# A change to a kernel

A Trainium2 kernel in Tile. Each change is traced through the code before it is run; then its result is given, and at the end why.

## The inputs

The reference program's inputs, by name, type and shape:

~~~text
x: float32 [8, 512, 256]
ctx_1024: float32 [8, 64, 256]
mask_BxSxS2_ik1: int32 [8, 512, 64]
L0_attn_W_q: float32 [256, 256]
L0_attn_W_k: float32 [256, 256]
L0_attn_W_v: float32 [256, 256]
L0_attn_W_o: float32 [256, 256]
L0_attn_W_down_kv: float32 [256, 64]
L0_attn_W_up_k: float32 [64, 256]
L0_attn_W_up_v: float32 [64, 256]
L0_ffn_W_exp: float32 [256, 1024]
L0_ffn_b_exp: float32 [1024]
L0_ffn_up_weights: float32 [10, 512, 2, 2]
L0_ffn_up_bias: float32 [1024]
L0_ffn_down_weights: float32 [10, 512, 2, 2]
L0_ffn_W_con: float32 [1024, 256]
L0_ffn_b_con: float32 [256]
L0_ffn_down_bias: float32 [256]
L1_attn_wq: float32 [1024, 256]
L1_attn_w_kv_down: float32 [128, 256]
L1_attn_w_k_up: float32 [1024, 128]
L1_attn_w_v_up: float32 [1024, 128]
L1_attn_wo: float32 [256, 1024]
L1_xattn_Wq1: float32 [256, 512]
L1_xattn_Wk1: float32 [256, 512]
L1_xattn_Wv1: float32 [256, 512]
L1_xattn_Wk2: float32 [256, 512]
L1_xattn_Wv2: float32 [256, 512]
L1_xattn_Wo: float32 [512, 256]
L1_xattn_bo: float32 [256]
L1_ffn_gamma: float32 [256]
L1_ffn_beta: float32 [256]
L1_ffn_router_w: float32 [8, 256]
L1_ffn_W1: float32 [8, 256, 1024]
L1_ffn_W2: float32 [8, 1024, 256]
~~~

## The kernel

This version passes the check below. Parts that the changes do not touch are left out, as marked.

~~~python
from contextlib import ExitStack, contextmanager
from functools import partial
import numpy as np
import concourse.bass as bass
import concourse.tile as tile
from concourse import mybir
from concourse._compat import with_exitstack
from concourse.masks import make_identity
F32 = mybir.dt.float32
I32 = mybir.dt.int32
AF = mybir.ActivationFunctionType
ALU = mybir.AluOpType
AX = mybir.AxisListType
PSUM = bass.MemoryType.PSUM
P = 128
S = 512
D = 256
S2 = 64
NT = S // P
KC = D // P
NEG = -1.0e30
LN_EPS = 1e-5
PE = mybir.EngineType.PE
SLOT = 2048
TILES = 2
def _pipeline(units, stages, later=None, pieces=1):
    units = list(units)
    stages = [s if isinstance(s, tuple) else (k, s) for k, s in enumerate(stages)]
    for step in range(len(units) + max(k for k, _ in stages)):
        for k, stage in stages:
            if 0 <= step - k < len(units):
                stage(*units[step - k])
        for _ in range(pieces):
            if later:
                later.pop(0)()
    while later:
        later.pop(0)()
@with_exitstack
def decoder_kernel(ctx: ExitStack, tc: tile.TileContext, a: dict, out: bass.AP):
    nc = tc.nc
    NB = a["x"].shape[0]
    NE = a["mo_w1"].shape[0]
    REGION = NB * S
    ETILES = REGION // P
    DOUBLES, SINGLES = 2 * REGION // (TILES * P), NE - 1
    EARLY = 2 * (REGION - S) // (TILES * P) - (NE - 1)
    ROW = D + NE + 1
    pe, act, dve, pool, sp = nc.tensor, nc.scalar, nc.vector, nc.gpsimd, nc.sync
    const = ctx.enter_context(tc.tile_pool(name="const", bufs=1))
    ring = ctx.enter_context(tc.tile_pool(name="ring", bufs=8))
    work = ctx.enter_context(tc.tile_pool(name="work", bufs=2))
    pp = {}
    @contextmanager
    def psum(name, s, t, o):
        pool_of = partial(tc.tile_pool, space=PSUM, reuse_waits="tile")
        with (
            pool_of(name=f"ps_s{name}", bufs=s) as pp["s"],
            pool_of(name=f"ps_t{name}", bufs=t) as pp["t"],
            pool_of(name=f"ps_o{name}", bufs=o) as pp["o"],
        ):
            pp["one"] = o == 1
            yield
    def phase(name):
        return tc.tile_pool(name=name, bufs=2, side="right", reuse_waits="tile")
    def slot(name):
        return ring.tile([P, SLOT], F32, tag="slot", name=name)
    def s_tile(name):
        return pp["s"].tile([P, 2, 512], F32, tag="s", name=name)
    def t_tile(name):
        return pp["t"].tile([P, 4, P], F32, tag="t", name=name)
    def o_tile(name):
        return pp["o"].tile([P, 512], F32, tag="o", name=name)
    def u_tile(name):
        return t_tile(name).rearrange("p i n -> p (i n)") if pp["one"] else o_tile(name)
    n_evac = [0]
    def evac(dst, src):
        n_evac[0] += 1
        if n_evac[0] % 2:
            dve.tensor_copy(dst, src)
        else:
            act.copy(dst, src)
    ident = const.tile([P, P], F32, name="ident")
    make_identity(nc, ident)
    mhalf = const.tile([P, NT], F32, name="mhalf")
    pool.memset(mhalf, -0.5)
    one = const.tile([1, 1], F32, name="one")
    pool.memset(one, 1.0)
    row16 = const.tile([P, 4], F32, name="row16")
    pool.memset(row16, 0.0)
    pool.affine_select(
        out=row16, in_=row16, compare_op=ALU.not_equal, fill=1.0, base=-16, pattern=[[-32, 4]], channel_multiplier=1
    )
    aug = const.tile([P, 1], F32, name="aug")
    dve.tensor_reduce(aug, row16, AX.X, ALU.add)
    noaug = const.tile([P, 1], F32, name="noaug")
    dve.tensor_scalar(noaug, aug, -1.0, 1.0, ALU.mult, ALU.add)
    xs = [const.tile([P, NT, D], F32, name=f"x{b}") for b in range(NB)]
    def load_x(b):
        sp.dma_start(out=xs[b], in_=a["x"][b].rearrange("(i p) d -> p i d", p=P))
    load_x(0)
    def rows(w):
        return w.rearrange("(c p) n -> p c n", p=P)
# ... lines 103 to 112 left out
    wo0 = const.tile([P, KC, D], F32, name="wo0")
# ... lines 114 to 133 left out
    upb = const.tile([P, 8], F32, name="upb")
    sp.dma_start(out=upb, in_=a["ff_upb"].rearrange("(c p) -> p c", p=P))
    dnb = const.tile([P, D], F32, name="dnb")
    dnb2 = work.tile([P, D], F32, tag="r", name="dnb2", bufs=1)
    sp.dma_start(out=dnb, in_=a["ff_bcon"].partition_broadcast(P))
    sp.dma_start(out=dnb2, in_=a["ff_dbias"].partition_broadcast(P))
    pool.tensor_tensor(dnb, dnb, dnb2, ALU.add)
    bo1 = const.tile([P, D], F32, name="bo1")
    sp.dma_start(out=bo1, in_=a["xa_bo"].partition_broadcast(P))
    ctxT = const.tile([P, KC, NB * S2], F32, name="ctxT")
    sp.dma_start(out=ctxT, in_=rows(a["ctxT"]))
    small = const.tile([P, 16], F32, name="small")
    sp.dma_start(out=small, in_=a["small"])
    hmask, rev = small[:, 0:8], small[:, 8:16]
    def transposed(dst, src, width=D):
        for c in range(width // P):
            t = t_tile("tT")
            for i in range(NT):
                pe.transpose(t[:, i, :], src[:, i, c * P : (c + 1) * P], ident)
            evac(dst[:, c, :], t.rearrange("p i n -> p (i n)"))
    def x_transposed(b):
        xT = work.tile([P, KC, S], F32, tag="xT", name="xT")
        transposed(xT, xs[b])
        return xT
    def normed(dst, r, on_act=False, then=None):
        st = work.tile([P, NT, 6], F32, tag="st", name="st")
        mv = work.tile([P, NT, 2], F32, tag="mv", name="mv")
        ve = work.tile([P, NT], F32, tag="ve", name="ve")
        rs = work.tile([P, NT], F32, tag="rs", name="rs")
        for i in range(NT):
            dve.bn_stats(st[:, i, :], r[:, i, :])
            dve.bn_aggr(mv[:, i, :], st[:, i, :])
        dve.tensor_scalar(ve, mv[:, :, 1], LN_EPS, None, ALU.add)
        pool.tensor_tensor(rs, ve, mhalf, ALU.pow)
        def scaling(held=lambda instruction: instruction):
            if on_act:
                dve.scalar_tensor_tensor(ve, mv[:, :, 0], -1.0, rs, ALU.mult, ALU.mult)
            for i in range(NT):
                if on_act:
                    held(
                        act.activation(dst[:, i, :], r[:, i, :], AF.Identity, bias=ve[:, i : i + 1], scale=rs[:, i : i + 1])
                    )
                    continue
                dve.tensor_scalar(
                    dst[:, i, :], r[:, i, :], mv[:, i, 0:1], rs[:, i : i + 1], ALU.subtract, ALU.mult
                )
        if then is None:
            scaling()
        else:
            then.append(scaling)
    def r_tile():
        return work.tile([P, NT, D], F32, tag="r", name="r", bufs=1)
    def project_and_norm(b, lhs, w, n, plus, later=None):
        r = r_tile()
        def piece(i2):
# ... lines 189 to 200 left out
            if i2 == NT // 2 - 1:
                normed(xs[b], r)
        for i2 in range(NT // 2):
            if later is None:
                piece(i2)
            else:
                later.append(partial(piece, i2))
    def p_tile(n=S, bufs=3):
        return ph.tile([P, 2, n], F32, tag="p", name="p", bufs=bufs)
    def pt_tile(bufs=2):
        return ph.tile([P, 2, NT, P], F32, tag="pt", name="pt", bufs=bufs)
    def col(name, n):
        return work.tile([P, n], F32, tag=name, name=name, bufs=4)
    def masked_softmax(s, p, m, n, scale, sums, at):
        nm = col("nm", 2)
        for j in range(2):
            dve.tensor_tensor_reduce(
                out=p[:, j, 0:n],
                in0=s[:, j, 0:n],
                in1=m,
                scale=-scale,
                scalar=3.0e38,
                op0=ALU.add,
# ... lines 224 to 226 left out
        for j in range(2):
            act.activation(
                p[:, j, 0:n], p[:, j, 0:n], AF.Exp,
                bias=nm[:, j : j + 1], scale=-1.0, accum_out=sums[:, at + j : at + j + 1],
            )
    def probs_transposed(p, pt, n):
        for j in range(2):
            t = t_tile("tP")
            for k in range(n):
                pe.transpose(t[:, k, :], p[:, j, k * P : (k + 1) * P], ident)
            evac(pt[j], t[:, 0:n, :])
    def butterfly_ops(bfly, bias_row, ahead=4):
        def in_turn(*operands):
            tc.keep_in_program_order(pool.tensor_tensor(*operands))
        def coef(name, k, at, rows_):
            w = bfly.tile([P, 512], F32, tag="coef", name="coef", bufs=ahead + 1)
            sp.dma_start(out=w[0:rows_], in_=a[name][k, at].partition_broadcast(rows_))
            return w
        def stage(name, k, ys, cross):
# ... lines 246 to 248 left out
            for y, rows_, n in ys:
                v = y.rearrange("p c (k two s) -> p c k two s", two=2, s=stride)
                va, vb = [[v[:, c, :, j, :] for c in range(n)] for j in range(2)]
                def temp(name):
                    t = bfly.tile([P, KC, 512], F32, tag=name, name=name, bufs=1)
                    return [t[0:rows_, c].rearrange("p (k s) -> p k s", s=stride) for c in range(n)]
                def scaled_by(dst, src, w, rows_=rows_):
                    in_turn(dst, src, w[0:rows_].rearrange("p (k s) -> p k s", s=stride), ALU.mult)
                t1, t2 = temp("bt1"), temp("bt2")
                for at, dst, src in ((to_a, t1, vb), (to_b, t2, va), (0, va, va), (3, vb, vb)):
                    for c in range(n):
                        yield partial(coef, name, k, at, rows_) if c == 0 else None, partial(scaled_by, dst[c], src[c]), True
                    if at in (0, 3):
                        for c in range(n):
                            yield None, partial(in_turn, src[c], src[c], (t1 if at == 0 else t2)[c], ALU.add), False
        def stages():
            row = bias_row.unsqueeze(1)
            for k in range(10):
                yield from stage("ff_upw", k, ((wup, P, KC), (row, 1, 1)), (1, 2))
            for k in reversed(range(10)):
                yield from stage("ff_dnw", k, ((wdnT, P, KC),), (2, 1))
        waiting, coefs, last = [], 0, None
        for fetch, run, mult in stages():
            waiting.append((fetch and fetch(), run, mult))
            coefs += fetch is not None
            while coefs == ahead:
                w, run, mult = waiting.pop(0)
                if w is not None:
# ... lines 277 to 283 left out
    live = {}
    def qk_tiles():
        q = ph.tile([P, S], F32, tag="q", name="q")
        k = ph.tile([P, S], F32, tag="k", name="k")
        return q, k
    def l0_prepare(b):
        def turn(c):
            if c == 0:
                live["xT", b] = work.tile([P, KC, S], F32, tag="xT", name="xT")
            t = t_tile("tT")
            for i in range(NT):
                pe.transpose(t[:, i, :], xs[b][:, i, c * P : (c + 1) * P], ident)
            act.copy(live["xT", b][:, c, :], t.rearrange("p i n -> p (i n)"))
        def latent():
            xT = live["xT", b]
            latT = work.tile([P, S], F32, tag="lat", name="lat")
            o = t_tile("o_lat").rearrange("p i n -> p (i n)")
            for k in range(KC):
                pe.matmul(o[0:64, :], lhsT=wlat[:, k, :], rhs=xT[:, k, :], start=(k == 0), stop=(k == KC - 1))
            act.copy(latT[0:64, :], o[0:64, :])
            live["lat", b] = latT
        def values():
# ... lines 306 to 308 left out
            for t in range(NT):
# ... lines 310 to 315 left out
                )
            act.copy(
                v[:, :, 0:272].rearrange("p i (h n) -> p i h n", n=17)[:, :, :, 0:16],
                s.rearrange("p j (i h n) -> p (j i) h n", i=2, n=16),
            )
        return [partial(turn, 0), partial(turn, 1), latent, values]
    def l0_project(b, g):
        xT, latT = live["xT", b], live["lat", b]
        q, k = qk_tiles()
        s = s_tile("s_qk")
        for c in range(KC):
            pe.matmul(s[:, 0, :], lhsT=wq0[:, c, g * P : (g + 1) * P], rhs=xT[:, c, :], start=(c == 0), stop=(c == KC - 1))
        pe.matmul(s[:, 1, :], lhsT=wupk[:, g * P : (g + 1) * P], rhs=latT[0:64, :], start=True, stop=True)
        act.copy(q, s[:, 0, :])
        act.activation(k, s[:, 1, :], AF.Identity, bias=aug)
        live["qk", b, g] = q, k
        live["mx", b, g] = col("mx", 16).rearrange("p (i j) -> p i j", i=NT)
        live["diag", b, g] = diags[g % 2]
    def l0_maxima(b, g, i):
# ... lines 335 to 337 left out
        for pair in range(2):
# ... lines 339 to 344 left out
            for j in range(2):
                h = 2 * pair + j
                dve.tensor_tensor_reduce(
                    out=scored[:, h, :],
                    in0=s[:, j, :],
                    in1=decay[:, i, :],
                    scale=1.0,
                    scalar=-3.0e38,
                    op0=ALU.mult,
# ... lines 354 to 366 left out
    def l0_shift(b, g):
        q, k = live.pop(("qk", b, g))
        mx = live.pop(("mx", b, g))
        dve.tensor_reduce(
            mneg.rearrange("p i (j r) -> p i j r", r=32)[:, :, :, 16], mx.unsqueeze(3), AX.X, ALU.max, negate=True
        )
        t = t_tile("tM")
# ... lines 374 to 377 left out
        for name, x, tab in (("kr", k, rise), ("kf", k, fall), ("qf", q, fall), ("qr", q, rise)):
            t = ph.tile([P, S], F32, tag=name, name=name)
            pool.tensor_tensor(t, x, tab, ALU.mult)
            made.append(t)
        live["st", b, g] = made
    def l0_probs(b, g, kt):
# ... lines 384 to 397 left out
        for s in s2:
            pt = ph.tile([P, 2, S], F32, tag="pt", name="pt", bufs=3)
            tc.keep_in_program_order(act.activation(pt, s, AF.Exp, scale=1.0 / 16.0))
            pts.append(pt)
        live["pt", b, g, kt] = pts
    def l0_values(b, g, kt):
        pts = live.pop(("pt", b, g, kt))
        if kt == 0:
            live["o", b, g] = o_tile("o_pv")
# ... lines 407 to 416 left out
        if kt == NT - 1:
            oT = ph.tile([P, S], F32, tag="oT", name="oT", bufs=1)
            act.copy(oT, live.pop(("o", b, g)))
            live["oT", b, g] = oT
            del live["st", b, g], live["diag", b, g]
    def l0_finish(b, g):
        if g == 0:
            live["att", b] = work.tile([P, NT, D], F32, tag="att", name="att")
# ... lines 425 to 437 left out
    def l0_output(b):
        made = {}
        def turn(c):
            if c == 0:
                if b == NB - 1:
                    made["aT"] = work.tile([P, KC, S], F32, tag="xT", name="aT")
                else:
                    made["aT"] = ph.tile([P, KC, S], F32, tag="aT", name="aT", bufs=1)
            aT = made["aT"]
            t = t_tile("tT")
            for i in range(NT):
                pe.transpose(t[:, i, :], live["att", b][:, i, c * P : (c + 1) * P], ident)
            act.copy(aT[:, c, :], t.rearrange("p i n -> p (i n)"))
        def product(i2):
            if i2 == 0:
# ... lines 453 to 455 left out
            for j in range(2):
                i = 2 * i2 + j
                for c in range(KC):
                    pe.matmul(
                        o[:, j, :], lhsT=aT[:, c, i * P : (i + 1) * P], rhs=wo0[:, c, :], start=(c == 0), stop=(c == KC - 1)
                    )
            dve.tensor_tensor(r[:, 2 * i2 : 2 * i2 + 2, :], o, xs[b][:, 2 * i2 : 2 * i2 + 2, :], ALU.add)
            if i2 == 1:
                normed(xs[b], r, on_act=True, then=None if b == NB - 1 else scalings)
        return [partial(turn, 0), partial(turn, 1), partial(product, 0), partial(product, 1)]
    with tc.tile_pool(name="bfly", bufs=1, side="right") as bfly, phase("l0_self") as ph, psum("a", 3, 1, 1):
        vaug = [ph.tile([P, NT, 288], F32, name=f"vaug{n}", bufs=1) for n in range(2)]
        mneg = ph.tile([P, NT, P], F32, name="mneg", bufs=1)
        pool.memset(mneg, 0.0)
        for n in range(2):
            pool.memset(vaug[n], 1.0)
        scored = slot("scored").rearrange("p (h n) -> p h n", h=4)
        diags = [slot(f"diag{i}").rearrange("p (i h n) -> p i h n", i=NT, h=4) for i in range(2)]
        bias_row = bfly.tile([1, 1024], F32, name="bias_row")
# ... lines 475 to 477 left out
        later, scalings = [], []
        with tc.manual_schedule(engines={PE}):
            turn0, turn1, latent, values = l0_prepare(0)
            turn0()
# ... lines 482 to 484 left out
            for c in range(KC):
                for k in range(KC):
# ... lines 487 to 492 left out
                    )
            act.copy(wlat.rearrange("p c n -> p (c n)"), o[:, 0 : KC * 64])
            latent()
            l0_project(*units[0])
            between = [values, partial(l0_project, *units[1])]
            for i in range(NT):
                l0_maxima(*units[0], i)
# ... lines 500 to 505 left out
        for n, (b, g) in enumerate(units):
            maxima = [(*units[n + 2], i) for i in range(NT)] if n + 2 < len(units) else []
            if n == 0:
                maxima = [(*units[1], i) for i in range(2, NT)] + maxima
            if g == 0 and b + 1 < NB:
                later.extend(l0_prepare(b + 1))
            for kt in range(NT):
# ... lines 513 to 515 left out
                elif n:
                    l0_values(*units[n - 1], NT - 1)
                for _ in range(-(-len(maxima) // (NT - kt))):
                    l0_maxima(*maxima.pop(0))
                if kt == 1 and n + 1 < len(units):
                    l0_shift(*units[n + 1])
                if kt == 1:
                    if scalings:
                        scalings.pop(0)(tc.keep_in_program_order)
                elif kt == 2:
                    if n:
# ... lines 527 to 529 left out
                else:
                    if kt and n + 3 < len(units):
                        l0_project(*units[n + 3])
                    if later:
# ... lines 534 to 546 left out
        for f in range(8):
            pe.matmul(o[:, f : f + 1], lhsT=bias_row[0:1, f * P : (f + 1) * P], rhs=one, start=True, stop=True)
        dve.tensor_tensor(upb, o[:, 0:8], upb, ALU.add)
    ctx.enter_context(psum("b", 2, 3, 1))
# ... lines 551 to 558 left out
    def weights_of_layer_1():
        sp.dma_start(out=wqT, in_=rows(a["at_wqT"]))
        sp.dma_start(out=wkdT, in_=rows(a["at_wkdT"]))
        sp.dma_start(out=wkuT, in_=a["at_wkuT"])
        sp.dma_start(out=wvuT, in_=a["at_wvuT"])
        sp.dma_start(out=cs[:, 0, :], in_=a["rope"][0])
        for h in range(0, P, 32):
            sp.dma_start(out=cs[h : h + 32, 1, :], in_=a["rope"][1][h ^ 32 : (h ^ 32) + 32, :])
        sp.dma_start(out=causal, in_=a["causal"])
    def nothing(*_):
        pass
    def turned_x(b):
        xT = work.tile([P, KC, S], F32, tag="xT", name="xT")
        for c in range(KC):
            t = t_tile("tT")
            for i in range(NT):
                pe.transpose(t[:, i, :], xs[b][:, i, c * P : (c + 1) * P], ident)
            act.copy(xT[:, c, :], t.rearrange("p i n -> p (i n)"))
        return xT
    def l0x_keys(b):
        bd = ph.tile([P, KC, 8, S2], F32, tag="bd", name="bd")
        for c in range(KC):
            pool.tensor_tensor(
                bd[:, c],
                ctxT[:, c, b * S2 : (b + 1) * S2].unsqueeze(1).to_broadcast([P, 8, S2]),
                hmask.unsqueeze(2).to_broadcast([P, 8, S2]),
                ALU.mult,
            )
        mi = ph.tile([P, NT, S2], I32, tag="mi", name="mi")
        sp.dma_start(out=mi, in_=a["mask"][b].rearrange("(i p) k -> p i k", p=P))
        bias = ph.tile([P, NT, S2], F32, tag="bias", name="bias")
        dve.tensor_scalar(bias, mi, 1.0, 4.0e9, ALU.subtract, ALU.mult)
        live["bd", b], live["bias", b] = bd, bias
    def l0x_scores(b, i):
        xT, bd, bias = live["xT", b], live["bd", b], live["bias", b]
        if i == 0:
            live["sums", b] = ph.tile([P, NT, 16], F32, tag="sums", name="sums")
        ss = [s_tile("s_xs") for _ in range(2)]
        for c in range(KC):
            for r in range(4):
                quarter = slice(32 * r, 32 * r + 32)
                pe.matmul(
                    ss[r // 2][:, r % 2, c * P : (c + 1) * P],
                    lhsT=xT[quarter, c, i * P : (i + 1) * P],
                    rhs=bd[quarter, c, 2 * r : 2 * r + 2].rearrange("p h k -> p (h k)"),
                    start=True,
                    stop=True,
                )
        p = ph.tile([P, 16, S2], F32, tag="p", name="p")
        mx = col("mx16", 16)
        for j, s in enumerate(ss):
            dve.tensor_tensor(
                p[:, 8 * j : 8 * j + 8].rearrange("p (r h) k -> p r h k", r=2),
                s[:, :, 0 : 2 * P].rearrange("p r (h k) -> p r h k", k=S2),
                bias[:, i, :].unsqueeze(1).unsqueeze(1).to_broadcast([P, 2, 4, S2]),
                ALU.add,
            )
        dve.tensor_reduce(mx, p, AX.X, ALU.max)
        pool.tensor_tensor(p, p, mx.unsqueeze(2).to_broadcast([P, 16, S2]), ALU.subtract)
        act.activation(p, p, AF.Exp, scale=0.25)
        dve.tensor_reduce(live["sums", b][:, i, :], p, AX.X, ALU.add)
        live["p", b, i] = p
    def l0x_transposes(b, i):
        pf = live.pop(("p", b, i)).rearrange("p h k -> p (h k)")
        if i == 0:
            live["pt", b] = ph.tile([P, 8, S], F32, tag="pt", name="pt", bufs=1)
        pt = live["pt", b]
        for c in range(2):
            t = t_tile("tP")
            for h in range(4):
                pe.transpose(t[:, h, :], pf[:, (4 * c + h) * P : (4 * c + h + 1) * P], ident)
            act.copy(pt[:, 4 * c : 4 * c + 4, i * P : (i + 1) * P], t)
    def l0x_values(b):
        pt = live.pop(("pt", b))
        s = s_tile("s_xpv")
        for c in range(KC):
            for r in range(4):
                pe.matmul(
                    s[32 * r : 32 * r + 32, c, :],
                    lhsT=v2[b % 2][:, 4 * c + r, :],
                    rhs=pt[:, 2 * r + c, :],
                    start=True,
                    stop=True,
                )
        oT = ph.tile([P, KC, S], F32, tag="oT", name="oT", bufs=1)
        for c in range(KC):
            act.copy(oT[:, c, :], s[:, c, :])
        live["oT", b] = oT
        if b + 2 < NB:
            l0x_context(b + 2)
    def l0x_context(b):
        for j in range(2):
            sp.dma_start(
                out=v2[b % 2][64 * j : 64 * (j + 1), :, 16 * j : 16 * (j + 1)],
                in_=a["ctx"][b * S2 : (b + 1) * S2, :].rearrange("k (h two n) -> k h two n", two=2, n=16)[:, :, j, :],
            )
    def l0x_back(b):
        oT, sums = live.pop(("oT", b)), live.pop(("sums", b))
        rsum = ph.tile([P, NT, 16], F32, tag="rsum16", name="rsum16")
        for i in range(NT):
            dve.reciprocal(
                rsum[:, i, :].rearrange("p (c r e) -> p c r e", c=KC, r=4),
                sums[:, i, :].rearrange("p (r c e) -> p c r e", c=KC, r=4),
            )
        rx = ph.tile([P, NT, D], F32, tag="rx", name="rx", bufs=1)
        for i2 in range(2):
            t = t_tile("tO")
            for j in range(2):
                i = 2 * i2 + j
                for c in range(KC):
                    pe.transpose(t[:, 2 * j + c, :], oT[:, c, i * P : (i + 1) * P], ident)
            two = slice(2 * i2, 2 * i2 + 2)
            dve.tensor_tensor(
                rx[:, two, :].rearrange("p i (h n) -> p (i h) n", n=16),
                t.rearrange("p i (h n) -> p (i h) n", n=16),
                rsum[:, two, :].rearrange("p i h -> p (i h)").unsqueeze(2).to_broadcast([P, 32, 16]),
                ALU.mult,
            )
            dve.tensor_tensor(rx[:, two, :], rx[:, two, :], xs[b][:, two, :], ALU.add)
        normed(xs[b], rx, on_act=True, then=backs)
    ups, downs, backs, ends = [], [], [], []
    def ffn(b):
        xT = turned_x(b)
        gs = gates[b % 2]
        made = {}
        xb = work.tile([P, NT, D], F32, tag="att", name="xb")
        pool.tensor_tensor(xb, xs[b], dnb.unsqueeze(1).to_broadcast([P, NT, D]), ALU.add)
        def up(f2):
            s = s_tile("s_h")
            for j in range(2):
                f = 2 * f2 + j
                for c in range(KC):
                    pe.matmul(
                        s[:, j, :],
                        lhsT=wup[:, c, f * P : (f + 1) * P],
                        rhs=xT[:, c, :],
                        start=(c == 0),
                        stop=(c == KC - 1),
                    )
            for j in range(2):
                f = 2 * f2 + j
                act.activation(gs[f], s[:, j, :], AF.Gelu, bias=upb[:, f : f + 1])
        def down(n):
            if n == 0:
                made["r"] = r_tile()
            r = made["r"]
            i, half = n // 2, n % 2
            i2, j = i // 2, i % 2
            if j == 0 and half == 0:
                made["o"] = (t_tile("o_out").rearrange("p i n -> p (i n)") if i2 else o_tile("o_out")).rearrange(
                    "p (i n) -> p i n", i=2
                )
            for f in range(4 * half, 4 * half + 4):
                pe.matmul(
                    made["o"][:, j, :],
                    lhsT=gs[f][:, i * P : (i + 1) * P],
                    rhs=wdn[:, f, :],
                    start=(f == 0),
                    stop=(f == 7),
                )
            if j == 0 or half == 0:
                return
            two = slice(2 * i2, 2 * i2 + 2)
            dve.tensor_tensor(r[:, two, :], made["o"], xb[:, two, :], ALU.add)
            if i2 == 1:
                normed(xs[b], r, on_act=True, then=ends)
        ups.extend(partial(up, f2) for f2 in range(4))
        waiting.append([partial(down, n) for n in range(2 * NT)])
    waiting = []
    with phase("l0_context_ffn") as ph, tc.manual_schedule(engines={PE}):
        v2 = [ph.tile([P, 8, 32], F32, name=f"v2{n}", bufs=1) for n in range(2)]
        for n in range(2):
            pool.memset(v2[n], 0.0)
            l0x_context(n)
        l0x_keys(0)
        live["xT", 0] = turned_x(0)
        more = [slot(f"gate{n}") for n in range(2)]
        few = ph.tile([P, 8, S], F32, name="few", bufs=1)
        gates = [
            [few[:, f, :] for f in range(8)],
            [more[f // 4][:, f % 4 * S : (f % 4 + 1) * S] for f in range(8)],
        ]
        weights_of_layer_1()
        wdn = ph.tile([P, 8, D], F32, tag="wdn", name="wdn", bufs=1)
        def wdn_piece(f):
            t = t_tile("tW")
            for j in range(4):
                pe.transpose(t[:, j, :], wdnT[:, j % 2, (f + j // 2) * P : (f + j // 2 + 1) * P], ident)
            act.copy(wdn[:, f : f + 2, :].rearrange("p f n -> p (f n)"), t.rearrange("p j n -> p (j n)"))
        steps_ = [(b, i) for b in range(NB) for i in range(NT)]
        early = unfinished + [partial(wdn_piece, f) for f in range(0, 8, 2)]
        def one(queue):
            if queue:
                queue.pop(0)()
            elif early:
                early.pop(0)()
        def scale(queue):
            if queue:
                queue.pop(0)(tc.keep_in_program_order)
        for n in range(len(steps_) + 3):
            b, i = n // NT, n % NT
            if n < len(steps_):
                l0x_scores(b, i)
            if i == 3 and waiting and (len(waiting) > 1 or not ups):
                downs.extend(waiting.pop(0))
            one(downs)
            one(ups)
            scale(ends)
            if 0 < n <= len(steps_):
                l0x_transposes(*steps_[n - 1])
            if i == 0 and b:
                l0x_values(b - 1)
            if i == 1 and b:
                l0x_back(b - 1)
            if i == 2 and b:
                scale(backs)
            if i == 2 and b + 1 < NB:
                live["xT", b + 1] = turned_x(b + 1)
            if i == 0 and b + 1 < NB:
                l0x_keys(b + 1)
            if downs:
                downs.pop(0)()
            if i == 2 and b:
                ffn(b - 1)
        while ups or downs or waiting:
            if ups:
                ups.pop(0)()
            if not downs and waiting and (len(waiting) > 1 or not ups):
                downs.extend(waiting.pop(0))
            for _ in range(2):
                if downs:
                    downs.pop(0)()
                scale(ends)
        scale(ends)
    turned = slot("turned").rearrange("p (two j n) -> p two j n", two=2, j=2)
    woT1 = slot("woT1").rearrange("p (c n) -> p c n", c=8)
    sp.dma_start(out=woT1, in_=rows(a["at_woT"]))
    def big_tile(name, bufs=1):
        return ph.tile([P, 8, S], F32, tag="big", name=name, bufs=bufs)
    dram = ctx.enter_context(tc.tile_pool(name="dram", bufs=1, space=bass.MemoryType.DRAM))
    rows_in = dram.tile([NE * REGION, ROW], F32, name="rows_in")
    total = dram.tile([NB * S + P, D], F32, name="total")
    keep = ctx.enter_context(tc.tile_pool(name="routing", bufs=1))
    inumbers = keep.tile([P, NB * NT + NE], I32, name="inumbers")
    numbers = keep.tile([P, NB * NT + NE], F32, name="numbers")
    tokens_at = keep.tile([P, NB * NT + 1], F32, name="tokens_at")
    pool.iota(inumbers[:, 0 : NB * NT + 1], pattern=[[P, NB * NT + 1]], base=0, channel_multiplier=1)
    dve.tensor_copy(tokens_at, inumbers[:, 0 : NB * NT + 1])
    zero = keep.tile([P, ROW], F32, name="zero")
    pool.memset(zero, 0.0)
    dve.tensor_copy(zero[:, D + NE : D + NE + 1], tokens_at[:, NB * NT : NB * NT + 1])
    fills = rows_in.rearrange("(n r p) d -> n p r d", p=P, r=NT)
    for n in range(NE * REGION // (NT * P)):
        sp.dma_start(out=fills[n], in_=zero.unsqueeze(1).to_broadcast([P, NT, ROW]))
    def l1_prepare(b, c):
        cols = slice(c * P, (c + 1) * P)
        def turn():
            live["xT", b] = x_transposed(b)
        def latent():
            xT = live["xT", b]
            latT = work.tile([P, S], F32, tag="lat", name="lat")
            o = u_tile("o_lat")
            for k in range(KC):
                pe.matmul(o, lhsT=wkdT[:, k, :], rhs=xT[:, k, :], start=(k == 0), stop=(k == KC - 1))
            evac(latT, o)
            live["lat", b] = latT
        def q_and_k():
# ... lines 826 to 830 left out
            qk = ph.tile([P, 2, S], F32, tag="qk", name="qk", bufs=3)
# ... lines 832 to 834 left out
            for h in range(0, P, 32):
                g = h ^ 32
                pool.dma_start(out=qk[h : h + 32], in_=other[g : g + 32], accum_op=ALU.add)
            live["qk", b, c] = qk
        def v():
            latT = live["lat", b]
            t = t_tile("t_v")
            for j in range(NT):
                pe.matmul(t[:, j, :], lhsT=latT[:, j * P : (j + 1) * P], rhs=wvuT[:, cols], start=True, stop=True)
            v = ph.tile([P, NT, P], F32, tag="vc", name="vc", bufs=3)
            act.copy(v, t)
            qk = live.pop(("qk", b, c))
            live["qkv", b, c] = qk[:, 0, :], qk[:, 1, :], v
# ... lines 848 to 850 left out
    GROUPS = ((0, 1), (2,), (3,))
    def scaled(p, sums, n):
        rsum = col("rsum", 4)
        dve.reciprocal(rsum[:, 0:2], sums[:, 0:2])
        for j in range(2):
            dve.tensor_scalar(p[:, j, 0:n], p[:, j, 0:n], rsum[:, j : j + 1], None, ALU.mult)
    put_off = []
    def l1_scores(b, c, m):
# ... lines 859 to 861 left out
        p = ph.tile([P, 2, width], F32, tag=f"p{m}", name="p")
        sums = col("sums", 4)
        at = 0
        for i in GROUPS[m]:
# ... lines 866 to 876 left out
        at = 0
        for g, i in enumerate(GROUPS[m]):
            n = (i + 1) * P
            masked_softmax(
                s[:, :, at : at + n], p[:, :, at : at + n], causal[:, S - n : S], n, 1.0 / 8.0, sums, 2 * g
            )
            scaled(p[:, :, at : at + n], sums[:, 2 * g : 2 * g + 2], n)
            at += n
        live["p", b, c, m] = p
    def l1_blocks(m):
        ats = [sum(j + 1 for j in GROUPS[m] if j < i) for i in GROUPS[m]]
        return [
            [(i, at + k) for i, at in zip(GROUPS[m], ats) if k <= i] for k in range(GROUPS[m][-1] + 1)
        ]
    def l1_transposes(b, c, m):
        p = live.pop(("p", b, c, m))
        pt = pt_tile(bufs=3)
        order = [at for block in l1_blocks(m) for _, at in block]
        for j in range(2):
            t = t_tile("tP")
            for n, at in enumerate(order):
                pe.transpose(t[:, n, :], p[:, j, at * P : (at + 1) * P], ident)
            act.copy(pt[:, j, 0 : len(order), :], t[:, 0 : len(order), :])
        live["pt", b, c, m] = pt
    def out_done(b, c, o, w, n, plus, then=None):
        if c == 0:
            live["aT", b] = big_tile("aT")
        aT = live["aT", b]
        evac(aT[:, c, :], o)
        if c == n - 1:
            project_and_norm(b, aT, w, n, plus(), put_off)
            if then:
                then(b)
    def l1_values(b, c):
        _, _, v = live.pop(("qkv", b, c))
        o = o_tile("o_pv")
        for m in BEHIND:
            pt = live.pop(("pt", b, c, m))
            n = 0
            for k, block in enumerate(l1_blocks(m)):
                cols = slice(block[0][0] * P, (block[-1][0] + 1) * P)
                for j in range(2):
                    pe.matmul(
                        o[64 * j : 64 * (j + 1), cols],
                        lhsT=v[:, k, 64 * j : 64 * (j + 1)],
                        rhs=pt[:, j, n : n + len(block), :].rearrange("p k n -> p (k n)"),
                        start=(k == 0),
                        stop=(k == GROUPS[m][-1]),
                    )
                n += len(block)
        out_done(b, c, o, woT1, 8, lambda: xs[b])
    BEHIND = (1, 2, 0)
    with phase("l1_self") as ph, tc.manual_schedule(engines={PE}):
        for u, what in ((0, 0), (0, 0), (0, 0), (0, 0), (1, 0)):
            pieces_of[units[u]].pop(what)()
        for at in range(len(units) + 1):
            this = units[at] if at < len(units) else None
            before = units[at - 1] if at else None
            if this:
                b, c = this
                shared = pieces_of[b + 1, 0] if c == 5 and b + 1 < NB else []
                l1_scores(*this, 1)
                l1_scores(*this, 2)
                if shared:
                    shared.pop(0)()
                if at + 1 < len(units):
                    pieces_of[units[at + 1]].pop()()
                if at + 2 < len(units):
                    pieces_of[units[at + 2]].pop(-2)()
            if before:
# ... lines 947 to 954 left out
            if before:
                l1_values(*before)
        while put_off:
            put_off.pop(0)()
    q1_k1 = slot("q1_k1")
# ... lines 960 to 970 left out
    HALF = (S + S2) // 2
    k2 = slot("k2").rearrange("p (c n) -> p c n", c=4)
    pts = [[slot("pt").rearrange("p (k n) -> p k n", k=NT) for _ in range(2)] for _ in range(2)]
    for c in range(4):
        o = u_tile("o_k2")
# ... lines 976 to 984 left out
    def l1x_context_values(b):
        o = u_tile("o_v2")
        for kc in range(KC):
            pe.matmul(o, lhsT=ctxT[:, kc, b * S2 : (b + 2) * S2], rhs=wv2[:, kc, :], start=(kc == 0), stop=(kc == KC - 1))
        vx = [ph.tile([P, S], F32, tag=f"vx{n}", name="vx") for n in range(2)]
        evac(vx[0], o)
        for n in range(2):
            sp.dma_start(out=vx[1][S2 * n : S2 * (n + 1)], in_=vx[0][S2 * (1 - n) : S2 * (2 - n)])
        live["vx", b], live["vx", b + 1] = vx, vx[::-1]
    def l1x_share(b):
        live["xT", b] = x_transposed(b)
    def l1x_project(b, c, what):
        xT = live["xT", b]
        cols = slice(c * P, (c + 1) * P)
        if what == 0:
            q = ph.tile([P, S], F32, tag="q", name="q")
            live["qk", b, c] = q, ph.tile([P, S + 2 * S2], F32, tag="k", name="k")
        if what < 2:
# ... lines 1003 to 1005 left out
            if what == 0:
                act.mul(live["qk", b, c][0], t, 0.125)
            else:
                k = live["qk", b, c][1]
                dve.tensor_copy(k[:, S2 : S2 + S], t)
                for h, at in ((0, S2 + S), (64, 0)):
                    pool.tensor_copy(k[h : h + 64, at : at + S2], k2[h : h + 64, c, b * S2 : (b + 1) * S2])
            return
        t = t_tile("t_v")
# ... lines 1015 to 1023 left out
        v = ph.tile([P, NT, P], F32, tag="vc", name="vc", bufs=3)
        act.copy(v, t)
        live["qkv", b, c] = *live.pop(("qk", b, c)), v
    def l1x_ahead(b, c, i):
        nb, nc_ = (b, c + 1) if c < 3 else (b + 1, 0)
        if i != 1:
            if nb < NB:
                l1x_project(nb, nc_, {0: 0, 2: 1, 3: 2}[i])
        elif b + 1 < NB:
            if c == 1 and b % 2:
                l1x_context_values(b + 1)
            elif c == 2:
                l1x_share(b + 1)
    def l1x_scores(b, c, i):
        q, k, _ = live["qkv", b, c]
        p = p_tile(S + S2, bufs=4)
        sums = col("sums", 4)
        nm = col("nm", 2)
        ss = [s_tile("s_sc")[:, :, 0:HALF] for _ in range(2)]
# ... lines 1043 to 1049 left out
        for j, s in enumerate(ss):
            dve.tensor_reduce(nm[:, j : j + 1], s, AX.XY, ALU.max, negate=True)
            act.activation(
                p[:, j, :].rearrange("p (t n) -> p t n", t=2), s, AF.Exp, bias=nm[:, j : j + 1], accum_out=sums[:, j : j + 1]
            )
        scaled(p, sums, S + S2)
        live["p", b, c, i] = p
    def l1x_transposes(b, c, i):
        p = live.pop(("p", b, c, i)).rearrange("p j n -> p (j n)")
        if i == 0:
            live["pt", b, c] = pts[c % 2], ph.tile([P, S], F32, tag="pt2", name="pt2")
        pt, pt2 = live["pt", b, c]
        t = t_tile("tP2")[:, 0, :]
        pe.transpose(t, p[:, S : S + P], ident)
        evac(pt2[:, i * P : (i + 1) * P], t)
        for j in range(2):
            t = t_tile("tP")
            for k in range(NT):
                pe.transpose(t[:, k, :], p[:, (S + P) * j + k * P : (S + P) * j + (k + 1) * P], ident)
            evac(pt[j][:, :, i * P : (i + 1) * P], t)
    def l1x_values(b, c, k):
        if k == 0:
            live["o", b, c] = o_tile("o_pv")
        o = live["o", b, c]
        pt, pt2 = live["pt", b, c]
        _, _, v = live["qkv", b, c]
        vx = live["vx", b]
        for j in range(2):
            pe.matmul(
                o[64 * j : 64 * (j + 1)], lhsT=v[:, k, 64 * j : 64 * (j + 1)], rhs=pt[j][:, k, :], start=(k == 0), stop=False
            )
        if k < NT - 1:
# ... lines 1082 to 1086 left out
        def plus():
            xb = work.tile([P, NT, D], F32, tag="att", name="xb")
            pool.tensor_tensor(xb, xs[b], bo1.unsqueeze(1).to_broadcast([P, NT, D]), ALU.add)
            return xb
        out_done(b, c, o, wo1, 4, plus, routed)
    gb = keep.tile([P, 2, KC], F32, name="gb")
    sp.dma_start(out=gb[:, 0, :], in_=a["mo_gamma"].rearrange("(c p) -> p c", p=P))
    sp.dma_start(out=gb[:, 1, :], in_=a["mo_beta"].rearrange("(c p) -> p c", p=P))
    rw = keep.tile([P, KC, NE], F32, name="rw")
    sp.dma_start(out=rw, in_=rows(a["mo_rwT"]))
    ones = keep.tile([P, P], F32, name="ones")
    under = keep.tile([P, P], F32, name="under")
    pool.memset(ones, 1.0)
    pool.affine_select(
        out=under, in_=ones, compare_op=ALU.is_gt, fill=0.0, base=0, pattern=[[1, P]], channel_multiplier=-1
    )
    steps = keep.tile([P, ETILES], F32, name="steps")
    region = keep.tile([P, NE], F32, name="region")
    count = keep.tile([P, NE], F32, name="count")
# ... lines 1106 to 1111 left out
    def e_tile(name):
        return work.tile([P, NT, NE], F32, tag=name, name=name, bufs=1)
    def e_col(name):
        return work.tile([P, NT], F32, tag=name, name=name, bufs=1)
    def over_e(c):
        return c.unsqueeze(2).to_broadcast([P, NT, NE])
    def over_i(c):
        return c.unsqueeze(1).to_broadcast([P, NT, NE])
    def route_norm(b):
        z = keep.tile([P, NT, ROW], F32, tag="zr", name="z")
        normed(z[:, :, 0:D], xs[b])
        dve.tensor_scalar(xs[b], xs[b], 2.0, None, ALU.mult)
        sp.dma_start(out=total[b * S : (b + 1) * S, :].rearrange("(i p) d -> p i d", p=P), in_=xs[b])
        live["z", b] = z
    def route_transposes(b):
        z = live["z", b]
        xnT = work.tile([P, KC, S], F32, tag="xT", name="xnT")
# ... lines 1129 to 1155 left out
        act.activation(pr, pr, AF.Exp, scale=1.0 / 1.5)
# ... lines 1157 to 1160 left out
    def greatest(pick, left):
        top, hit = e_col("top"), e_tile("hit")
        dve.tensor_reduce(top, left, AX.X, ALU.max)
        dve.tensor_tensor(hit, left, over_e(top), ALU.is_equal)
        dve.tensor_tensor(hit, hit, over_i(rev), ALU.mult)
        dve.tensor_reduce(top, hit, AX.X, ALU.max)
        dve.tensor_tensor(pick, over_i(rev), over_e(top), ALU.is_equal)
        return pick
    def route_picks(b):
# ... lines 1170 to 1174 left out
        picked = work.tile([P, NT + 1, NE], F32, tag="both", name="both", bufs=1)
        pool.memset(picked[:, NT, :], 0.0)
        both, z = picked[:, 0:NT, :], live["z", b]
# ... lines 1178 to 1181 left out
    def route_places(b):
        picks, picked = live.pop(("picks", b))
        o = u_tile("o_rank")
        tiles = picked.rearrange("p i e -> p (i e)")
# ... lines 1186 to 1194 left out
        for k in range(2):
            dve.tensor_tensor(hit, picks[k], rank, ALU.mult)
            dve.tensor_reduce(place, hit, AX.X, ALU.add)
            row = work.tile([P, NT], I32, tag=f"irow{k}", name="irow", bufs=2)
# ... lines 1199 to 1206 left out
    tables = ctx.enter_context(tc.tile_pool(name="tables", bufs=1))
    def e_vec(name):
        return tables.tile([P, NE], F32, name=name)
    def passed(dst, c, less, every, op):
        at = steps[:, 0 : ETILES : every]
        n = ETILES // every
        grid = tables.tile([P, NE, ETILES], F32, tag="grid", name="grid")[:, :, 0:n]
        dve.tensor_scalar(dst, c, -float(less), None, ALU.add)
        dve.tensor_tensor(grid, dst.unsqueeze(2).to_broadcast([P, NE, n]), at.unsqueeze(1).to_broadcast([P, NE, n]), op)
        dve.tensor_reduce(dst, grid, AX.X, ALU.add)
    def up_to(dst, n):
        t = tables.tile([P, NE, NE], F32, tag="cum", name="cum")
        dve.tensor_tensor(t, rev.unsqueeze(1).to_broadcast([P, NE, NE]), rev.unsqueeze(2).to_broadcast([P, NE, NE]), ALU.is_ge)
        dve.tensor_tensor(t, t, n.unsqueeze(1).to_broadcast([P, NE, NE]), ALU.mult)
        dve.tensor_reduce(dst, t, AX.X, ALU.add)
    def taken(dst, n, cum, limit):
        dve.tensor_tensor(dst, cum, n, ALU.subtract)
        dve.tensor_scalar(dst, dst, float(limit), None, ALU.min)
        dve.scalar_tensor_tensor(dst, cum, float(limit), dst, ALU.min, ALU.subtract)
    def look_up(e, tile_, mine, n, count_of, cum, first, size):
        spread = [P, n, NE]
        off = tables.tile([P, NE], F32, tag="off", name="off")
# ... lines 1229 to 1233 left out
        past = tables.tile([P, EARLY, NE], F32, tag="past", name="past")[:, 0:n]
# ... lines 1235 to 1243 left out
        none = tables.tile([P, EARLY], F32, tag="none", name="none")[:, 0:n]
        dve.tensor_scalar(none, e, NE - 0.5, float(NE * ETILES - TILES), ALU.is_gt, ALU.mult)
        dve.tensor_tensor(tile_, tile_, none, ALU.max)
    def whole_numbers(tab, name):
        dve.tensor_scalar(tab[:, 0, :], tab[:, 0, :], float(NE - 1), None, ALU.min)
        itab = tables.tile([1, 2, tab.shape[2]], I32, name=name)
        dve.tensor_copy(itab, tab[0:1])
        return itab
    tables_rows = ctx.enter_context(tc.tile_pool(name="rows", bufs=1))
    used = e_vec("used")
    mine1 = tables.tile([P, EARLY, NE], F32, name="mine1")
    LATE = DOUBLES - EARLY
    mine2 = tables.tile([P, LATE + SINGLES + 1, NE], F32, name="mine2")
    where = {}
    def early_blocks():
        full, cum = e_vec("full"), e_vec("cum1")
        passed(full, count, TILES * P, TILES, ALU.is_ge)
        up_to(cum, full)
        tab = tables.tile([P, 2, EARLY], F32, name="tab1")
        look_up(tab[:, 0, :], tab[:, 1, :], mine1, EARLY, full, cum, None, TILES)
        taken(used, full, cum, EARLY)
        itab = whole_numbers(tab, "itab1")
        for n in range(EARLY):
            where[n] = itab[:, :, n], mine1[:, n, :], TILES
    def late_blocks():
        tiles, pairs, cum, more = e_vec("tiles"), e_vec("pairs"), e_vec("cum2"), e_vec("more")
        n = LATE + SINGLES + 1
        tab = tables.tile([P, 2, n], F32, name="tab2")
# ... lines 1272 to 1293 left out
    def moe_load(n, into):
        at, _, size = where[n]
        cells = tables.tile([1, 2], I32, tag="cells", name="cells", bufs=8)
# ... lines 1297 to 1301 left out
        xr = into.tile([P, TILES, ROW], F32, tag="xr", name="xr")[:, 0:size]
# ... lines 1303 to 1306 left out
    def moe_pre(n):
        size = where[n][2]
        xr = live["load", n][0]
        xnT = ph.tile([P, KC, TILES * P], F32, tag="xnT", name="xnT")[:, :, 0 : size * P]
# ... lines 1311 to 1322 left out
    def moe_up(n):
# ... lines 1324 to 1326 left out
        h = ph.tile([P, 8, TILES * P], F32, tag="h", name="h").rearrange("p f n -> p (f n)")[:, 0 : 8 * size * P]
# ... lines 1328 to 1343 left out
    def moe_down(n):
# ... lines 1345 to 1357 left out
        wt = ph.tile([P, TILES, NE], F32, tag="wt", name="wt", bufs=2)[:, 0:size]
        share = ph.tile([P, TILES], F32, tag="share", name="share", bufs=2)[:, 0:size]
        to = ph.tile([P, TILES], I32, tag="to", name="to", bufs=4)[:, 0:size]
# ... lines 1361 to 1365 left out
        y = ph.tile([P, TILES, D], F32, tag="y", name="y", bufs=3)
# ... lines 1367 to 1377 left out
    AHEAD = 1
    def routed(b):
        pieces = [partial(f, b) for f in (route_norm, route_transposes, route_odds, route_picks, route_places)]
        if b == NB - 1:
            last_route.extend(pieces[:1] + 2 * [nothing] + pieces[1:])
            return
        product = put_off.pop()
        put_off.extend([lambda: (product(), pieces[0]()), nothing] + pieces[1:])
        if b == NB - 2:
            put_off.append(early_blocks)
            put_off.extend(partial(moe_load, n, tables_rows) for n in range(AHEAD))
# ... lines 1389 to 1398 left out
    ph = ctx.enter_context(phase("l1_experts"))
    last_route.append(late_blocks)
    xrows = ctx.enter_context(tc.tile_pool(name="xrows", bufs=5, side="right"))
# ... lines 1402 to 1409 left out
    for b in range(NB):
        y = ph.tile([P, NT, D], F32, tag="y_out", name="y_out", bufs=4)
        normed(y, halves[b], on_act=True)
        act.dma_start(out=out[b].rearrange("(p i) d -> p i d", p=P), in_=y)
def _shape_constants():
# ... lines 1415 to 1422 left out
    rope = np.stack([np.tile(cos.T, (2, 1)), np.tile(sin.T, (2, 1))])
# ... lines 1424 to 1430 left out
def _padded_heads(w):
    w = w.reshape(w.shape[0], -1, 16)
    return np.pad(w, ((0, 0), (0, 0), (0, 16))).reshape(w.shape[0], -1)
# ... lines 1434 to 1436 left out
    def maps(w):
        return w.transpose(0, 2, 3, 1).reshape(10, 4, 512)
# ... lines 1439 to 1478 left out
def kernel(**inputs):
# ... lines 1480 to 1483 left out
    for name, v in _arrays(inputs).items():
        arrays[f"in_{name}"] = v
        args[name] = nc.dram_tensor(f"in_{name}", v.shape, mybir.dt.from_np(v.dtype), kind="ExternalInput").ap()
    out = nc.dram_tensor("out_0", arrays["in_x"].shape, F32, kind="ExternalOutput").ap()
# ... lines 1488 to 1492 left out
~~~

## The check

Each version is built for the chip and then run in the instruction-level simulator with its race detector on. The run must end, and the outputs must be finite and agree with the reference within bounds. A version can fail by a data race, a semaphore race, a deadlock, NaN or inf, wrong values, a read of memory that it has not written, or a refusal by the build. The simulator fills memory that was never written with NaN and refuses most reads of bytes that still belong to an earlier tile. Tile gives a tile its slot at its first write; tiles of one tag take their slots in the order in which the code first writes them, while other ready work may be reordered; a deadlock over slots is found when the kernel is built.

## Change 1, to the kernel above

~~~diff
--- before.py
+++ after.py
@@ -21,6 +21,7 @@
 NEG = -1.0e30
 LN_EPS = 1e-5
 PE = mybir.EngineType.PE
+ALL = {PE, mybir.EngineType.Activation, mybir.EngineType.DVE, mybir.EngineType.Pool}
 SLOT = 2048
 TILES = 2
 def _pipeline(units, stages, later=None, pieces=1):
@@ -615,9 +616,11 @@
             )
         dve.tensor_reduce(mx, p, AX.X, ALU.max)
         pool.tensor_tensor(p, p, mx.unsqueeze(2).to_broadcast([P, 16, S2]), ALU.subtract)
-        act.activation(p, p, AF.Exp, scale=0.25)
-        dve.tensor_reduce(live["sums", b][:, i, :], p, AX.X, ALU.add)
         live["p", b, i] = p
+    def l0x_exps(b, i):
+        act.activation(live["p", b, i], live["p", b, i], AF.Exp, scale=0.25)
+    def l0x_sums(b, i):
+        dve.tensor_reduce(live["sums", b][:, i, :], live["p", b, i], AX.X, ALU.add)
     def l0x_transposes(b, i):
         pf = live.pop(("p", b, i)).rearrange("p h k -> p (h k)")
         if i == 0:
@@ -627,7 +630,8 @@
             t = t_tile("tP")
             for h in range(4):
                 pe.transpose(t[:, h, :], pf[:, (4 * c + h) * P : (4 * c + h + 1) * P], ident)
-            act.copy(pt[:, 4 * c : 4 * c + 4, i * P : (i + 1) * P], t)
+            copies.append(partial(act.copy, pt[:, 4 * c : 4 * c + 4, i * P : (i + 1) * P], t))
+    copies = []
     def l0x_values(b):
         pt = live.pop(("pt", b))
         s = s_tile("s_xpv")
@@ -674,7 +678,7 @@
                 rsum[:, two, :].rearrange("p i h -> p (i h)").unsqueeze(2).to_broadcast([P, 32, 16]),
                 ALU.mult,
             )
-            dve.tensor_tensor(rx[:, two, :], rx[:, two, :], xs[b][:, two, :], ALU.add)
+            pool.tensor_tensor(rx[:, two, :], rx[:, two, :], xs[b][:, two, :], ALU.add)
         normed(xs[b], rx, on_act=True, then=backs)
     ups, downs, backs, ends = [], [], [], []
     def ffn(b):
@@ -725,7 +729,7 @@
         ups.extend(partial(up, f2) for f2 in range(4))
         waiting.append([partial(down, n) for n in range(2 * NT)])
     waiting = []
-    with phase("l0_context_ffn") as ph, tc.manual_schedule(engines={PE}):
+    with phase("l0_context_ffn") as ph, tc.manual_schedule(engines=ALL):
         v2 = [ph.tile([P, 8, 32], F32, name=f"v2{n}", bufs=1) for n in range(2)]
         for n in range(2):
             pool.memset(v2[n], 0.0)
@@ -754,31 +758,44 @@
                 early.pop(0)()
         def scale(queue):
             if queue:
-                queue.pop(0)(tc.keep_in_program_order)
+                queue.pop(0)()
         for n in range(len(steps_) + 3):
             b, i = n // NT, n % NT
+            first = n == NT
             if n < len(steps_):
                 l0x_scores(b, i)
+            if 0 < n <= len(steps_):
+                l0x_sums(*steps_[n - 1])
             if i == 3 and waiting and (len(waiting) > 1 or not ups):
                 downs.extend(waiting.pop(0))
             one(downs)
-            one(ups)
-            scale(ends)
             if 0 < n <= len(steps_):
                 l0x_transposes(*steps_[n - 1])
+            if n <= NT:
+                while copies:
+                    copies.pop(0)()
+            if i == 1 and b > 1:
+                l0x_back(b - 1)
+            one(ups)
+            while copies:
+                copies.pop(0)()
+            if i == 2 and b > 1 or n == NT + 1:
+                scale(backs)
+            if i == 3:
+                scale(ends)
+            if n < len(steps_):
+                l0x_exps(b, i)
             if i == 0 and b:
                 l0x_values(b - 1)
-            if i == 1 and b:
-                l0x_back(b - 1)
-            if i == 2 and b:
-                scale(backs)
+            if first:
+                l0x_back(0)
             if i == 2 and b + 1 < NB:
                 live["xT", b + 1] = turned_x(b + 1)
+            if downs:
+                downs.pop(0)()
             if i == 0 and b + 1 < NB:
                 l0x_keys(b + 1)
-            if downs:
-                downs.pop(0)()
-            if i == 2 and b:
+            if i == 2 and b > 1 or n == NT + 1:
                 ffn(b - 1)
         while ups or downs or waiting:
             if ups:
@@ -788,7 +805,7 @@
             for _ in range(2):
                 if downs:
                     downs.pop(0)()
-                scale(ends)
+            scale(ends)
         scale(ends)
     turned = slot("turned").rearrange("p (two j n) -> p two j n", two=2, j=2)
     woT1 = slot("woT1").rearrange("p (c n) -> p c n", c=8)
~~~

### Trace

1. The diff in order.
 - `ALL` adds Activation, DVE and Pool to PE.
 - `l0x_scores` loses its Exp and sum. They become `l0x_exps` (Act, on `p`) and `l0x_sums` (DVE, `p` to `sums`).
 - `l0x_transposes` puts its two `act.copy` calls into `copies`, so the readers of two PSUM "t" tiles are issued later.
 - `l0x_back` moves the add on `rx` and `xs[b]` from DVE to Pool.
 - `manual_schedule(engines=ALL)` fixes the order of four engines over the phase, and `scale` drops `keep_in_program_order`.
 - The step loop is reordered: sums, downs, transposes, an early flush for `n <= NT`, back, ups, flush, scales, exps, values.
 - `l0x_back(0)` and `ffn(0)` get their own places at n=4 and n=5.
 - The tail loop calls `scale(ends)` once per pass.

2. Does the Pool add hold a legal operand? `rx` comes from `ph` and `xs[b]` from `const`, both SBUF. The two are fp32 with equal shapes. The Trainium skill (PSUM page) forbids GpSimd only PSUM operands. The PSUM tile `t` is read by the DVE multiply, which stays on DVE. This is legal.

3. Does a sum read `p` before the Exp? `live["p", b, i] = p` is set in `l0x_scores`. At step n `l0x_exps(b, i)` is issued, and at n+1 `l0x_sums(*steps_[n - 1])` reads it, before `l0x_transposes` pops the key.
 - n=0: scores, exps.
 - n=1: scores 1, sums 0, transposes 0, exps 1.
 - n=`len(steps_)`: sums and transposes of the last step.
 
 Every key is present. Tag "p" has two slots: p(n+1) is first written at n+1, and p(n-1) had its last reader at step n. The writers and readers are declared accesses, so Tile orders them.

4. Is `pt` (bufs=1) overwritten too early? `pt` of b is first written by a copy at n=4b+1. `l0x_values(b-1)` reads the old one at n=4b, earlier on PE. At n=4 the transposes of step 3 are flushed by `while copies` before values(0). At n=8 the second flush stands before values(1). Both orders are fine.

5. Are the sums complete for `l0x_back`? back(0) at n=4 follows sums of step 3 (same step) and values(0). back(1) at n=9 follows sums of step 7 at n=8 and `oT` at n=8. `rx` (bufs=1) of back(0) is last read by `scale(backs)` at n=5, where `n == NT + 1`. The data is there.

6. How large is NB? `hmask, rev` have 8 columns and `over_i(rev)` needs [P, NT, NE], so NE=8. `EARLY` is 4(NB-1)-7, so it is positive only from NB=3. `l1x_context_values(b + 1)` at b=1 reads `ctxT` columns 128 to 256, and `ctxT` has NB*64, so NB is at least 4. The loop therefore has at least 16 scored steps.

7. Can PE wait for a PSUM slot that Act frees only behind PE's own later work? `psum("b", 2, 3, 1)` gives "t" three slots. For n > 4 the two tP tiles stay unread from `l0x_transposes` until the second `while copies`. Between these stand `l0x_back` (two tO tiles) and `one(ups)`.
 Trip n=9: tP0 and tP1 hold two slots. tO0 takes the third. Its DVE multiply needs only `rsum` and tO0, so the slot can be freed and tO1 takes it from the free pool. A spare slot is enough, and n=9 closes if no third "t" tile is open.

8. Is a third "t" tile open at a later back? `down(4)` has i=2, half=0, i2=1, j=0 and so takes `t_tile("o_out")`. It is read only by the DVE add in `down(7)`, since down 4 and 6 return on `half == 0`, and down 5 on `j == 0`. The queues by hand:
 - n=5: ffn(0) adds 4 ups, and `waiting` has 1 list.
 - n=6: ups 4 to 3.
 - n=7: i=3, `waiting` has length 1 and `ups` holds 3, so downs are not extended; ups to 2.
 - n=8: ups to 1. n=9: ups to 0.
 - n=10: b=2, i=2, `ffn(1)` adds 4 ups, and `waiting` has 2 lists.
 - n=11: i=3, length 2 > 1, downs receive the eight pieces of ffn(0). `one(downs)` runs down(0), `if downs` runs down(1); ups 4 to 3.
 - n=12: down(2), down(3); ups to 2.
 - n=13: b=3, i=1. `one(downs)` runs down(4), which opens `o_out` in "t".

9. Trip n=13 goes on. `0 < 13 <= len(steps_)`, so `l0x_transposes` of step 12 writes tP0 and tP1. The slots are now o_out, tP0, tP1: three of three. `n <= NT` is false, so no copy is issued. `i == 1 and b > 1` holds, so `l0x_back(2)` comes next, and `pe.transpose(t[:, 2 * j + c, :], ...)` needs a slot for its first "tO".
 The possible releases are these:
 - o_out: needs down(5), down(6) and down(7) on PE, all coded after this transpose.
 - tP0 or tP1: needs `act.copy`, which is coded after `one(ups)`.
 
 `one(ups)` has 2 entries here, so it runs an up: PE matmuls into "s_h", then two `act.activation(gs[f], ..., AF.Gelu, ...)`. Then come the copies.

10. Is this a closed cycle? With Act in `engines=ALL`, the copies follow the Gelus. The Gelus read the up's matmuls, which follow the tO transpose on PE. The tO transpose waits for the slot that a copy would release. So: tO on PE, copy on Act, Gelu on Act, up matmul on PE, tO on PE. Would a different free slot break it? None exists. Would an engine reorder? The manual order fixes PE and Act. The Trainium skill (TensorE page) allows only LDWEIGHTS to be pulled ahead, while the matmuls stay in order, and that frees no slot.

11. Did the earlier order avoid this? It had each `act.copy` right behind its transposes, with no up between, so tP slots were released before a tO tile. The first trips of the new loop are also safe: n=4 flushes through `n <= NT` before `l0x_back(0)`, and downs are empty at n=9. The fault is met first at n=13.

12. The remaining places, briefly. A `wdn_piece` taken by `one(ups)` uses one "t" slot, and its own copy follows at once. `turned_x` runs after the flush. The tail's single `scale(ends)` per pass follows the downs that fill it. Left-out lines (`unfinished`, `l0_output`) are not needed for the cycle.

13. Weighing. Pool operands, key order, `pt`, `rx` and sums all close. The slot cycle at n=13 rests on printed counts (three "t" slots, o_out open, two tP unread, two ups left) and holds on every schedule with the given engine orders. The forecast is a deadlock over PSUM slots, found when the kernel is built.

Verdict before the run: it deadlocks (chance of passing: 5 in 100).

### Result

The version deadlocked.

~~~text
DeadlockException: Deadlock detected!
Tile both_20236 (needed by I-20237, InstMemset from kernel.py::1193) is waiting for a slot of tag 'both' (without tag= or offset=, a tile's tag is its name) of pool 'work' (bufs=1); all of that tag's slots are held by both_19407.
Tile mi_8567 (needed by I-8568, InstDMACopy from kernel.py::589) is waiting for a slot of tag 'mi' (without tag= or offset=, a tile's tag is its name) of pool 'l0_context_ffn' (bufs=2); all of that tag's slots are held by mi_7979, mi_8273.
Tile tO_7728 (needed by I-7729, InstMatmult from kernel.py::673) is waiting for a slot of tag 't' of pool 'ps_tb' (bufs=3); all of that tag's slots are held by o_out_7706, tP_7712, tP_7717.
If the tiles on a line above must be live at the same time, raise bufs= for their tag or give some of them another tag.
  line 1505, in kernel: with tile.TileContext(nc) as tc:
~~~

## Trying a fix

Steps 8 to 10 found it: tO_7728 is the first "tO" of l0x_back(2) at n=13, and o_out_7706, tP_7712 and tP_7717 fill the three slots of ps_tb. The repair must issue both tP copies before l0x_back wherever b > 1.

~~~diff
--- before.py
+++ after.py
@@ -772,5 +772,5 @@
             if 0 < n <= len(steps_):
                 l0x_transposes(*steps_[n - 1])
-            if n <= NT:
+            if n <= NT or i == 1 and b > 1:
                 while copies:
                     copies.pop(0)()
~~~

At n=13 Act now reaches both copies before the Gelus, so two slots free for tO beside o_out; later trips with i == 1 repeat this. At i == 2 down(7) releases o_out before ffn takes its tiles, and the xT copies wait only for the next scores, which need no t slot. The mi and both lines look like followers of the blocked engines. A second order fault in later trips remains the risk, but the queues repeat every four steps, so passing is likely. Chance of passing: 86 in 100.

The patched version passed the check.

The run confirms that the third slot wait is gone and shows no fault behind it; the patched version was not run on a chip. The patch cures the cycle, giving up the delay of the copies behind the up at i == 1 from n=9 on. "must issue both tP copies before l0x_back wherever b > 1" is too strong: one released slot suffices, and step 7 shows that n=9 closes. By the same count, moving `l0x_back` behind the later flush would free both tP slots as well; that was not run.

## Why change 1 failed

A slot is released only when its tile's last reader has run, and with `engines=ALL` that reader keeps its coded place on Act. The rule comes from the message and from the manual order in the code. Before the change each `act.copy` stood directly behind its transposes and Act was outside the manual order, so no Gelu had to precede it.

On a chip. The build stops while the instructions are being ordered, so no program exists and nothing reaches a chip.

The trace in hindsight. The forecast was right, by the right cause. Steps 8 to 10 decided it and hold: the queue counts, the three open tiles and the order of PE and Act.

The pass of the patched version settles that the Pool add, the sums, `pt` and the tail loop hid no second fault that the check finds, and that the other two lines of the message needed no edit of their own.

To carry over. When a change delays the last reader of a pool's tile or fixes the order of that reader's engine, count per step every open tile of that tag, including one held across steps by a half-finished accumulation. Where a new tile finds every slot held, check that at least one slot's release waits for nothing that is coded, on the waiting instruction's engine, behind that instruction, be it through data or through the order of another engine.
